# A change to a kernel

A Trainium2 kernel in raw Bass for eight cores. Each change is traced through the code before it is run; then its result is given, and at the end why.

## The inputs

From the reference program:

~~~python
kernel_name = 'mk_prb_d2_jaxref_r4_139f95'
~~~

The reference program's inputs, by name, type and shape, before any split over the cores:

~~~text
L0_attn_x: float32 [4, 1024, 256]
L0_attn_W_qkv: float32 [256, 768]
L0_attn_b_qkv: float32 [768]
L0_attn_W_out: float32 [256, 256]
L0_attn_b_out: float32 [256]
L0_ffn_Wq: float32 [256, 256]
L0_ffn_routers: float32 [255, 256]
L0_ffn_leaf_keys: float32 [256, 256]
L0_ffn_leaf_values: float32 [256, 256]
L0_ffn_Wout_w: float32 [256, 256]
L0_ffn_Wout_b: float32 [256]
L1_attn_W_kqv: float32 [256, 768]
L1_attn_b_kqv: float32 [768]
L1_attn_W_o: float32 [256, 256]
L1_attn_b_o: float32 [256]
L1_ffn_router_w: float32 [256, 8]
L1_ffn_gate_w: float32 [8, 256, 256]
L1_ffn_up_w: float32 [8, 256, 256]
L1_ffn_down_w: float32 [8, 256, 256]
L1_ffn_shared_gate_w: float32 [256, 512]
L1_ffn_shared_up_w: float32 [256, 512]
L1_ffn_shared_down_w: float32 [512, 256]
~~~

## The kernel

This version passes the check below. Parts that the changes do not touch are left out, as marked.

~~~python
from contextlib import ExitStack
import concourse.bass as bass
from concourse import mybir
F32 = mybir.dt.float32
BF16 = mybir.dt.bfloat16
F32R = mybir.dt.float32r
ACT = mybir.ActivationFunctionType
ALU = mybir.AluOpType
AX = mybir.AxisListType
P = 128
B, T, D = 4, 1024, 256
CORES = 8
PER_SEQ = CORES // B
TB = T // P
OWN = TB // PER_SEQ
C = OWN * P
KD = D // P
H, DK = 16, 16
NODE, DEPTH = 255, 8
E, ES = 8, 2
EA = E + ES
FF = 256
EPS = 1e-5
SCALE = 1.0 / DK ** 0.5
NEG = -1.0e30
LOWEST = -3.0e38
G4 = 4
NG = H // G4
RUNS = [(3, 0, 0), (2, 0, 1), (1, 0, 2)]
PART_AT = ((0, 1, 2), (2, 1, 0))
ROWS = sum(n for n, _, _ in RUNS) * DK
MAXR = 3
TG = 8
GT = P // TG
Q4 = 4
UT = P // Q4
CH = 2
NCH = TB // CH
CT_ = CH * P
ROWS_0 = ROWS + TG
MX = GT * MAXR
ROWS_1 = ROWS + MAXR + OWN
KQ_UNITS = [(0, 0), (2, 0), (0, 1), (1, 0), (3, 0), (1, 1)]
A_UNITS = [(hh, i, part) for hh in range(G4) for i in range(OWN) for part in range((2 * (i + 1) * P + C - 1) // C)]
NU = len(A_UNITS)
NQ = 2 * EA
SHARED = 2 * ES
D_LAG = 3
WW = 3
NHS, NHR = 3, 3
GU = 3
ACC, CTX_BANK = 3, 5
OUT_BANK = 6
BANKS_ALONE, BANKS_BESIDE, BANKS_LAST, BANKS_END = (4, 5, 6, 7, 0, 1, 2, 3), (5, 6, 7), (4, 6, 7), (4,)
class Steps:
    def __init__(self, eng, sem):
        self.eng, self.sem, self.n = eng, sem, 0
    def did(self, instruction):
        instruction.then_inc(self.sem, 1)
        self.n += 1
        self.eng.wait_ge(self.sem, self.n)
def spread(main, other):
    merged, k = [], 0
    for i, item in enumerate(main):
        merged += [item] * (item is not None)
        upto = len(other) * (i + 1) // len(main)
        merged += other[k:upto]
        k = upto
    return merged
def key_tile(j):
    return 2 * (j % OWN) + j // OWN
def a_width(i, part):
    return min(C, 2 * (i + 1) * P - part * C)
def slot(i):
    order = []
    def of(kind, j, quads=False):
        if 0 <= j < TB:
            order.extend([(kind, 0, Q4 * j + b) for b in range(Q4)] if quads else [(kind, 0, j)])
# ... lines 79 to 110 left out
    order = []
# ... lines 112 to 123 left out
def keys_order():
    order = [e for u in range(len(KQ_UNITS)) for e in [("KQ", 0, u)] + [("KS", 0, u - 1)] * (u > 0)]
    order += [("V", 0, 0), ("KS", 0, len(KQ_UNITS) - 1)]
    return order + [("V", 0, j) for j in range(1, TB)]
def find_max(g):
    order, of_head = [], NU // G4
    for u in range(NU):
        hh, k = divmod(u, of_head)
        order.append(("A", g, u))
        if k in (2, 4) and hh == 2:
            order.append(("NT", g, k // 2 - 1))
        if k == of_head - 1 and hh % 2:
            order.append(("N", g, hh // 2))
    return order + [("NT", g, 2), ("NT", g, 3)]
LEAD = 8
OUTPUT = [[("O1", 0, 0), ("O2", 0, 0)], [], [("O3", 0, 0)], [("O4", 0, n) for n in range(OWN)]]
LOAD = (45, 45, 36, 36, 25, 25, 15, 15)
def attention_order():
    steps = [(g, t) for g in range(NG) for t in range(TB)]
    maxima = [e for g in range(1, NG) for e in find_max(g)]
    per_group, at = len(maxima) // (NG - 1), LEAD
    order, end = [("S0", 0, 0), ("S1", 0, 0)] + [("YT", 0, j) for j in range(OWN)], []
    for k, (g, t) in enumerate(steps):
        upto = min(len(maxima), LEAD + per_group * g + per_group * sum(LOAD[:t + 1]) // sum(LOAD))
        found, at = maxima[at:upto], max(at, upto)
        cut = [len(found) * m // 4 for m in range(5)]
        main = [(e, *steps[k + 1]) for e in ("S0", "S1") if k + 1 < len(steps)] + [("PV", g, t)]
        to = order if g < NG - 1 else end
        for m in range(4):
            to += found[cut[m]:cut[m + 1]] + main[m:m + 1]
        if t == 1 and g > 0:
            to.append(("CT", g - 1, 0))
        if t == TB - 1:
            to.append(("CE", g, 0))
        if g == NG - 1 and 2 <= t < 2 + len(OUTPUT):
            to += OUTPUT[t - 2]
    end += [("CT", NG - 1, 0), ("O1", 0, 1), ("O2", 0, 1), ("O3", 0, 1)] + [("O4", 0, OWN + n) for n in range(OWN)]
    return order, end
def orders():
    first = range(CH)
    enter = lambda tiles: [(e, 0, j) for e in ("norm0", "turn0") for j in tiles]
    low = lambda tiles: [("low0", 0, j) for j in tiles]
    alone = enter(first) + [("weights0", 0, 0)] + low(first) + [("weights0", 0, 1)]
    alone += [("qk0", 0, 0), ("qk0", 0, 1), ("split0", 0, 0), ("split0", 0, 1), ("weights0", 0, 2)] + [("stack0", 0, j) for j in first]
    alone += [("vg0", 0, 0), ("tree0", 0, 0), ("vload0", 0, 0), ("stats0", 0, 1)] + enter(range(CH, 2 * CH)) + low(range(CH, 2 * CH))
    for i in range(OWN + 2):
        alone += slot(i) + ([("wload", 0, 0)], [("wload", 0, 1)], [], [], [], [])[i]
        if i >= WW:
            n = i - WW
            alone += [("wload", 0, n + 1)] * (n > 0) + [("WH", 0, n), ("WL", 0, n)]
    alone.insert(alone.index(("exp0", 0, Q4)), ("weights0", 0, 3))
    rest = [e for i in range(OWN + 2, TB + 3) for event in slot(i)
            for e in [event] + [None] * (3 if i > TB and event[0] in ("ctx0", "clow0", "add0", "norm1", "turn1") else 0)]
    cut = rest.index(("low1", 0, OWN - 1)) + 7
    alone += rest[:cut] + [("logits", 0, 0)]
    beside = rest[cut:]
    experts, end = expert_order(), 5
    lead = find_max(1)[:LEAD]
    beside = spread(beside + keys_order() + find_max(0), experts[:-end]) + spread(lead, experts[-end:])
    return alone, beside, *attention_order()
ALONE, BESIDE, LAST, END = orders()
ORDER = ALONE + BESIDE + LAST + END
LAST_READ = {"turn0": "xlow_ready", "qk0": "qk_whole", "vg0": "tanh_done", "max0": "m0_maxed", "negT0": "nr0_ready",
             "exp0": "e0_ready", "pv0": "c0_evac", "leafT0": "llow_ready", "out0": "x2_done",
             "turn1": "blow_ready1", "logits": "lg_evac", "routeT": "cmbT_ready", "KQ": "kq_evac", "V": "v_evac",
             "A": "a_maxed", "NT": "nr_ready", "YT": "y_added", "CT": "cn_done", "O1": "wolow_ready"}
PER_GROUP = {"A": NU, "NT": G4, "CT": 1}
KEPT = {("G", 0, 0): [0], ("U", 0, 0): [1], ("G", 0, 1): [2], ("D", 0, 0): range(ACC, ACC + KD), ("PV", 0, 0): [CTX_BANK],
        ("O3", 0, 0): [OUT_BANK, OUT_BANK + 1]}
def share_banks():
    bank, before, last = {}, {}, {}
    for part, ring in ((ALONE, BANKS_ALONE), (BESIDE, BANKS_BESIDE), (LAST, BANKS_LAST), (END, BANKS_END)):
        turn = 0
        for event in part:
            if event[0] in LAST_READ:
                bank[event] = ring[turn % len(ring)]
                turn += 1
                before[event] = [last[bank[event]]] if bank[event] in last else []
                last[bank[event]] = event
            elif event in KEPT:
                before[event] = [last[n] for n in KEPT[event] if n in last]
    return bank, before
BANK, BANK_BEFORE = share_banks()
def build(nc, x, rows, w_qkv, b_qkv, w_out, b_out0, wq, routersT, leafT, woutT, wout_b, w_kqv, b_kqv, b_cols, w_o,
          b_o, router_w, w_gate, w_up, w_down, out):
    ctx = ExitStack()
    with ctx:
        def sb(name, shape, dt=F32):
            return ctx.enter_context(nc.sbuf_tensor(name, shape, dt))
        xs = sb("xs", [P, TB, D])
        w1_r = sb("w1_r", [P, 2, KD, 3 * D], F32R)
        wo_r = sb("wo_r", [P, 2, KD, D], F32R)
# ... lines 216 to 219 left out
        BV0, BOUT, BV, BO = 0, D, 2 * D, 3 * D
        ones_r = sb("ones_r", [P, P], F32R)
        bcols = sb("bcols", [P, 4 * KD])
        ident = sb("ident", [P, P])
# ... lines 224 to 240 left out
        rc = sb("rc", [P, NG, OWN, G4])
        LG = sb("LG", [P, OWN, E])
        LP = sb("LP", [P, OWN, E])
        CMB = sb("CMB", [P, OWN, E])
# ... lines 245 to 248 left out
        AREA = 40224
# ... lines 250 to 252 left out
        def take(shape, dt=F32, rows=P):
            words = 1
            for n in shape:
                words *= n
            if dt == BF16:
                words //= 2
            pieces.append(nc.alloc_sbuf_tensor_at(f"piece{len(pieces)}", [rows, *shape], dt, offset=base + 4 * free[0]))
            free[0] += (words + 7) // 8 * 8
            assert free[0] <= AREA, free[0]
            return pieces[-1][(slice(None),) * (1 + len(shape))]
# ... lines 263 to 282 left out
        KS = [take([G4, T], BF16) for _ in range(2)]
        QS = [take([G4, C], BF16) for _ in range(2)]
        vaug = take([TB, H, 32])
        XF = [take([C]) for _ in range(2)]
# ... lines 287 to 295 left out
        HS = [take([C]) for _ in range(NHS)]
        HR = [take([2, C], F32R) for _ in range(NHR)]
# ... lines 298 to 314 left out
        PT = [take([G4, C]) for _ in range(2)]
        ctxN = take([OWN, D])
        CA = take([C])
        cT = [take([2, C], F32R) for _ in range(KD)]
        YT = take([KD, C])
        assert free[0] <= end_at
        PS = ctx.enter_context(nc.psum_tensor("PS", [P, 8, C], F32))
        scr_rows = nc.dram_tensor("scr_rows", rows.shape, BF16).ap()
        scr_qk0 = nc.dram_tensor("scr_qk0", (NCH, 2, CH, Q4, 3, DK, H // KD, KD, UT), BF16).ap()
        scr_v0 = nc.dram_tensor("scr_v0", (2, H, TG, GT, 2 * DK), F32).ap()
        scr_c0 = nc.dram_tensor("scr_c0", (TB, Q4, KD + 1, DK // KD, H, P // Q4), F32).ap()
        scr_k = nc.dram_tensor("scr_k", (KD, 3, DK, H // KD, T), BF16).ap()
        scr_q = nc.dram_tensor("scr_q", (KD, 3, DK, H // KD, C), BF16).ap()
        scr_cmb = nc.dram_tensor("scr_cmb", (E, C), F32).ap()
        scr_own = nc.dram_tensor("scr_own", (2, TG, UT), BF16).ap()
# ... lines 330 to 335 left out
        s = {name: ctx.enter_context(nc.semaphore(name)) for name in (
# ... lines 337 to 356 left out
        def bank_reads(event):
            return [(s[LAST_READ[kind]], g * PER_GROUP.get(kind, 0) + n + 1) for kind, g, n in BANK_BEFORE.get(event, ())]
        def buffer0(j):
            return 1 if j // CH == 1 else 0
        LAST_IN_PLACE = {j: max((b for b in range(j) if (buffer0(b), b % CH) == (buffer0(j), j % CH)), default=None) for j in range(TB)}
        STACK_DMAS = 2 * len(RUNS)
        def tokens(j, n=P):
            return slice(j % OWN * P, j % OWN * P + n)
        def quad_columns(stack_, rows_, u, c):
            j, b = divmod(u, Q4)
            return stack_[buffer0(j)][0:rows_, j % CH, c, :, :].rearrange("p h (t b) -> p b (h t)", b=Q4)[:, b, :]
        def key_columns(part, half_):
            return part.rearrange("p (s c t) -> p s c t", c=2, t=P)[:, :, half_, :]
        in_tiles = lambda a: a.rearrange("p (s t) -> p s t", t=P)
        in_blocks = lambda a: a.rearrange("p (k t) -> p k t", k=KD)
        token_order = lambda a: a.rearrange("p (t c b) -> p c t b", c=Q4, b=Q4)
        by_quarter = lambda k: cS[:, :, k, :].rearrange("p c (t b) -> p c t b", b=Q4)
        output = lambda j, k: PS[:, OUT_BANK + j // 2, j % 2 * D:(j % 2 + 1) * D] if k == 0 else PS[:, j, 0:D]
        in_quads = lambda a: a.rearrange("p (c t) -> p c t", c=Q4)
        block = ctx.enter_context(nc.Block())
        @block.sync
        def _(sp):
            xv = x.rearrange("(n p) d -> p n d", p=P)
            wv = lambda w: w.rearrange("(k p) n -> p k n", p=P)
            row = lambda a: a.rearrange("(o n) -> o n", o=1)
            def load_expert(e):
                if e >= 2:
                    sp.wait_ge(s["elow_done"], e - 1)
                for o, w in enumerate((w_gate, w_up, w_down)):
                    sp.dma_start(raw[e % 2][:, :, o * FF:(o + 1) * FF], wv(w[e])).then_inc(raw_loaded[e % 2], 16)
            def load_runs(dst, keys, part, sem):
                at = 0
                for n, q_part, k_part in RUNS:
                    sp.dma_start(dst[at * DK:(at + n) * DK, :, :], part(k_part if keys else q_part, n)).then_inc(sem, 16)
                    at += n
            def copy_rows(j, sem):
                for stack_ in (QS0, KS0):
                    place, first = (stack_[b][ROWS:ROWS_0, k, :, :, :].rearrange("p c h t -> p (c h t)")
                                    for b, k in ((buffer0(j), j % CH), (0, 0)))
                    sp.dma_start(place, first).then_inc(sem, 16)
            sp.dma_start(xs[:, 0:CH, :], xv[:, 0:CH, :]).then_inc(s["x0_loaded"], 16)
            sp.dma_start(w0_s[:, :, 0:2 * D], wv(w_qkv)[:, :, 0:2 * D]).then_inc(s["w0_loaded"], 16)
            sp.dma_start(bcols[:, :], b_cols).then_inc(s["bcols_loaded"], 16)
            sp.dma_start(w0_s[:, :, 2 * D:3 * D], wv(w_qkv)[:, :, 2 * D:3 * D]).then_inc(s["wv_loaded"], 16)
            sp.dma_start(xs[:, CH:OWN, :], xv[:, CH:OWN, :]).then_inc(s["x1_loaded"], 16)
            for dst, src in ((wq_s, wq), (rT_s, routersT), (lT_s, leafT), (wwT_s, woutT)):
                sp.dma_start(dst, wv(src)).then_inc(s["folds_loaded"], 16)
# ... lines 404 to 407 left out
            for stack_, src in ((QS0, rows_q0), (KS0, rows_k0)):
                to = stack_[0][ROWS:ROWS_0, 0, :, :, :].rearrange("p c h t -> p (c h) t")
                sp.dma_start(to, src.unsqueeze(1).to_broadcast([TG, Q4 * H, UT])).then_inc(s["own_loaded"], 16)
            sp.dma_start(xs[:, OWN:TB, :], xv[:, OWN:TB, :]).then_inc(s["others_loaded"], 16)
            for dst, src in ((wout_s, w_out), (w1_s, w_kqv), (wo_s, w_o), (rw_s[:, :, :], router_w)):
                sp.dma_start(dst, wv(src)).then_inc(s["w_loaded"], 16)
            for kind, g, n in ORDER:
# ... lines 415 to 443 left out
                elif kind == "vg0":
# ... lines 445 to 447 left out
                    else:
                        sp.wait_ge(v0_loaded[n % 2], 16 * (n // 2))
                    sp.dma_start(scr_v0[n % 2, :, :, :, 0:DK].rearrange("g t c d -> (t c) g d"), Vt[n % 2]).then_inc(v0_stored[n % 2], 16)
                elif kind == "vload0":
                    sp.wait_ge(v0_stored[n % 2], 16 * (n // 2 + 1))
# ... lines 453 to 471 left out
                elif kind == "KS" and n in (3, 4) or kind == "YE":
                    for g_ in {3: (0,), 4: (1,), 0: (2, 3)}[n]:
                        sp.wait_ge(s["parts_stored"], 32 * (1 if g_ < 2 else 2))
                        if g_ == 0:
                            sp.wait_ge(s["rows_stored"], 16)
                        if g_ >= 2:
                            sp.wait_ge(s["y_done"], NQ)
                        h0 = g_ % 2 * G4
                        for dst, scr, side in ((KS[g_], scr_k, 1), (QS[g_], scr_q, 0)):
                            part = lambda p, k: scr[g_ // 2, p:p + k, :, h0:h0 + G4, :].rearrange("a d h t -> (a d) h t")
                            load_runs(dst, side == 1, part, stack[g_])
                        for dst, src, w in ((KS[g_], rows_k1, T), (QS[g_], rows_q1, C)):
                            sp.dma_start(dst[ROWS:ROWS_1, :, :], src.unsqueeze(1).to_broadcast([MAXR + OWN, G4, w])).then_inc(stack[g_], 16)
                elif kind == "O4" and n >= OWN:
                    sp.wait_ge(s["wo_added"], n + 1)
                    sp.dma_start(out.rearrange("(n p) d -> p n d", p=P)[:, n - OWN, :], xs[:, n - OWN, :]).then_inc(s["stored"], 16)
            sp.wait_ge(s["stored"], OWN * 16)
        @block.gpsimd
        def _(pool):
            G = nc.gpsimd
            step = Steps(pool, s["p_step"])
            for side in range(2):
                own = flat_in[side * K0 + MAXR * P:(side + 1) * K0].rearrange("(r t g) -> r t g", t=TG, g=GT)
                G.dma_start(scr_own[side].rearrange("r (t b) -> r t b", b=Q4), own[:, :, 0:Q4]).then_inc(s["own_stored"], 16)
            G.dma_start(scr_rows, rows).then_inc(s["rows_stored"], 16)
            G.memset(one[:, :], 1.0)
            step.did(G.memset(half[:, :], -0.5))
            def power(at, n, count):
                pool.wait_ge(s["var_ready"], count)
                G.tensor_tensor(rstd[:, at:at + n], var[:, at:at + n], half[:, 0:n], ALU.pow).then_inc(s["rstd_ready"], 1)
            step.did(G.memset(ident[:, :], 0.0))
            step.did(G.affine_select(out=ident[:, :], in_=ident[:, :], compare_op=ALU.not_equal, fill=1.0,
                                     base=0, pattern=[[-1, P]], channel_multiplier=1))
            G.tensor_scalar(ones_r[:, :], ident[:, :], 0.0, 1.0, ALU.mult, ALU.add).then_inc(s["consts_ready"], 1)
            G.memset(bias_r[:, :].bitcast(F32), 0.0).then_inc(s["zeros_ready"], 1)
            power(0, CH, 1)
# ... lines 508 to 516 left out
            step.did(G.affine_select(out=mask_k[:, :], in_=mask_k[:, :], compare_op=ALU.is_ge, fill=NEG,
                                     base=0, pattern=[[1, P]], channel_multiplier=-1))
            G.tensor_scalar(identb[:, :], ident[:, :], 1.0, None, ALU.mult).then_inc(s["const_done"], 1)
            pool.wait_ge(s["const_done"], 1)
            step.did(G.memset(pick[:, :], 1.0))
# ... lines 522 to 542 left out
            for kind, g, n in ORDER:
# ... lines 544 to 553 left out
                elif kind == "M":
                    h = HS[n % NHS]
                    pool.wait_ge(s["hs_ready"], n + 1)
                    if n < SHARED:
                        G.tensor_scalar(h, h, 0.5, None, ALU.mult).then_inc(s["hf_ready"], 1)
                    else:
                        r = n // 2 - ES
                        if n % 2 == 0:
                            pool.wait_ge(cb_loaded[r % 2], 16 * (r // 2 + 1))
                        G.tensor_tensor(h, h, cb[r % 2], ALU.mult).then_inc(s["hf_ready"], 1)
                elif kind == "X":
                    pool.wait_ge(s["hhigh_ready"], n + 1)
# ... lines 566 to 568 left out
                elif kind == "KQ" and n == 0:
                    pool.wait_ge(s["x2_done"], TB)
                    G.memset(vaug[:, :, :, DK:32], 1.0).then_inc(s["aug_ready"], 1)
        @block.vector
        def _(dve):
            V = nc.vector
            step = Steps(dve, s["d_step"])
            def low(to, whole, high):
                return V.tensor_tensor(to, whole, high.bitcast(F32), ALU.subtract)
            def variances(tile0, at, n):
                for j in range(n):
                    i = V.bn_stats(st[:, at + j, :], xs[:, tile0 + j, :])
                step.did(i)
                for j in range(n):
                    i = V.bn_aggr(mv[:, at + j, :], st[:, at + j, :])
                step.did(i)
                V.tensor_scalar(var[:, at:at + n], mv[:, at:at + n, 1], EPS, None, ALU.add).then_inc(s["var_ready"], 1)
# ... lines 586 to 590 left out
            def normed(to, j, at):
                return V.tensor_scalar(to, xs[:, j, :], mv[:, at:at + 1, 0], rstd[:, at:at + 1], ALU.subtract, ALU.mult)
            def negated_parts(nm_, rest, to):
                step.did(V.tensor_scalar(to[0], nm_, -1.0, None, ALU.mult))
                step.did(V.scalar_tensor_tensor(rest, nm_, -1.0, to[0], ALU.mult, ALU.subtract))
                step.did(V.tensor_copy(to[1], rest))
                return V.tensor_tensor(to[2], rest, to[1], ALU.subtract)
# ... lines 598 to 614 left out
            for kind, g, n in ORDER:
# ... lines 616 to 648 left out
                elif kind == "weights0" and n == 2:
                    dve.wait_ge(s["high_done"], 4)
                    low(rq_r[:, 1, :, :], PS[:, 0:2, 0:D], rq_r[:, 0, :, :])
                    low(lw_r[:, 1, :, :], PS[:, 2:4, 0:D], lw_r[:, 0, :, :]).then_inc(s["low_done"], 1)
                elif kind == "weights0":
                    for m, (r, w) in enumerate(((wout_r, wout_s), (w1_r[:, :, :, :], w1_s), (wo_r[:, :, :, :], wo_s),
# ... lines 655 to 668 left out
                elif kind == "ctx0":
# ... lines 670 to 672 left out
                    V.tensor_tensor(c_[:, :, 0:KD, :], c_[:, :, 0:KD, :], c_[:, :, KD, :].unsqueeze(2).to_broadcast([P, Q4, KD, P // Q4]),
                                    ALU.mult).then_inc(s["cx_ready"], 1)
                elif kind == "clow0":
                    dve.wait_ge(s["cxhigh_ready"], n + 1)
# ... lines 677 to 683 left out
                elif kind == "add0":
                    dve.wait_ge(s["out_done"], n + 1)
                    V.tensor_tensor(xs[:, n, :], PS[:, BANK["out0", 0, n], 0:D], xs[:, n, :], ALU.add).then_inc(s["x2_done"], 1)
                elif kind == "stats1":
                    dve.wait_ge(s["x2_done"], n + 1)
# ... lines 689 to 700 left out
                elif kind == "M":
                    h = HS[n % NHS]
                    dve.wait_ge(s["th_ready"], n + 1)
                    V.scalar_tensor_tensor(h, h, 1.0, PS[:, 2 * n % GU, :], ALU.add, ALU.mult).then_inc(s["gated"], 1)
                    dve.wait_ge(s["gated"], n + 1)
                    dve.wait_ge(s["gu_done"], 2 * n + 2)
                    V.tensor_tensor(h, h, PS[:, (2 * n + 1) % GU, :], ALU.mult).then_inc(s["hs_ready"], 1)
                elif kind == "WL" and n >= WW:
                    dve.wait_ge(s["ehigh_done"], n + 1)
                    dve.wait_ge(s["elow_done"], n)
                    low(ww[n % WW][:, 1, :, :], raw[n % 2], ww[n % WW][:, 0, :, :]).then_inc(s["elow_done"], 1)
                elif kind == "YT":
                    dve.wait_ge(s["yT_done"], n + 1)
                    V.tensor_tensor(xs[:, n, :], PS[:, BANK[event], 0:D], xs[:, n, :], ALU.add).then_inc(s["y_added"], 1)
                elif kind == "KS":
                    blk, half_ = KQ_UNITS[n]
# ... lines 717 to 731 left out
                elif kind == "N":
                    dve.wait_ge(s["a_maxed"], g * NU + (n + 1) * (NU // 2))
                    if g > 0:
                        dve.wait_ge(s["nsT_done"], (g - 1) * G4 + 2 * n + 2)
                    of = slice(2 * n, 2 * n + 2)
                    step.did(V.tensor_reduce(nm[:, of, :], nmp[:, of, :, :], AX.X, ALU.max))
                    negated_parts(nm[:, of, :], nmr[:, of, :], [ns[:, of, :, r] for r in range(MAXR)]).then_inc(s["ns_ready"], 1)
                elif kind == "CT":
                    dve.wait_ge(s["ctxT_done"], g + 1)
                    got = PS[:, BANK[event], :].rearrange("p (q h e) -> p q h e", q=OWN, h=G4)
                    step.did(V.reciprocal(rc[:, g, :, :], got[:, :, :, DK]))
                    V.tensor_tensor(ctxN[:, :, g * G4 * DK:(g + 1) * G4 * DK].rearrange("p q (h d) -> p q h d", d=DK),
                                    got[:, :, :, 0:DK], rc[:, g, :, :].unsqueeze(3).to_broadcast([P, OWN, G4, DK]),
                                    ALU.mult).then_inc(s["cn_done"], 1)
                elif kind == "O2":
                    dve.wait_ge(s["wohigh_ready"], n + 1)
                    low(cT[n][:, 1, :], PS[:, BANK["O1", 0, n], :], cT[n][:, 0, :]).then_inc(s["wolow_ready"], 1)
                elif kind == "O4":
                    j = n % OWN
                    if n < OWN:
                        dve.wait_ge(s["wo_done"], 2 * (j // 2) + 2)
                        dve.wait_ge(s["y_added"], j + 1)
                    else:
                        dve.wait_ge(s["wo_done"], n + 1)
                        dve.wait_ge(s["wo_added"], j + 1)
                    V.tensor_tensor(xs[:, j, :], output(j, n // OWN), xs[:, j, :], ALU.add).then_inc(s["wo_added"], 1)
        @block.scalar
        def _(act):
            A = nc.scalar
            def spread_weights(r):
                src = scr_cmb[r:r + 1, :].partition_broadcast(P).rearrange("p o t -> p (o t)")
                act.dma_start(cb[r % 2], src).then_inc(cb_loaded[r % 2], 16)
            act.wait_ge(s["w0_loaded"], 16)
            A.copy(w0_r[:, 0, :, 0:2 * D], w0_s[:, :, 0:2 * D]).then_inc(s["high_done"], 1)
            for kind, g, n in ORDER:
                event = (kind, g, n)
                if kind == "turn0":
                    act.wait_ge(s["xT_done"], n + 1)
                    A.copy(xb[:, n // OWN, 0, :, tokens(n)], in_blocks(PS[:, BANK[event], 0:D])).then_inc(s["xhigh_ready"], 1)
                elif kind == "qk0":
                    ch, side = divmod(n, 2)
# ... lines 773 to 786 left out
                elif kind == "weights0" and n == 1:
                    act.wait_ge(s["wv_loaded"], 16)
                    A.copy(w0_r[:, 0, :, 2 * D:3 * D], w0_s[:, :, 2 * D:3 * D]).then_inc(s["high_done"], 1)
                    act.wait_ge(s["bsum_ready"], 1)
                    act.wait_ge(s["zeros_ready"], 1)
                    A.copy(bias_r[0:1, :], braw[:, 0:4 * D]).then_inc(s["high_done"], 1)
                elif kind == "weights0" and n == 2:
                    act.wait_ge(s["fold_done"], 1)
                    A.copy(rq_r[:, 0, :, :], PS[:, 0:2, 0:D])
                    A.copy(lw_r[:, 0, :, :], PS[:, 2:4, 0:D]).then_inc(s["high_done"], 1)
                elif kind == "weights0" and n == 3:
                    act.wait_ge(s["w_loaded"], 4 * 16)
                    for r, w in ((wout_r, wout_s), (w1_r[:, :, :, :], w1_s), (wo_r[:, :, :, :], wo_s),
                                 (rw_r[:, :, :, :], rw_s[:, :, :])):
                        A.copy(r[:, 0, :, :], w).then_inc(s["high_done"], 1)
                elif kind == "vg0":
                    act.wait_ge(s["proj_done"], n + 1)
                    if n >= 2:
                        act.wait_ge(v0_stored[n % 2], 16 * (n // 2))
                    if n >= 1:
                        act.wait_ge(s["leaf_ready"], n)
                    A.copy(Vt[n % 2], PS[:, BANK[event], 0:D].rearrange("p (h d) -> p h d", d=DK)).then_inc(s["v0_ready"], 1)
                    A.activation(gates[:, 0:NODE], PS[:, BANK[event], D:D + NODE], ACT.Tanh, scale=0.5).then_inc(s["tanh_done"], 1)
                    act.wait_ge(s["tanh_done"], n + 1)
                    A.activation(gates[:, 0:NODE], gates[:, 0:NODE], ACT.Copy, scale=0.5, bias=0.5).then_inc(s["gate_ready"], 1)
                elif kind == "negT0":
                    act.wait_ge(s["n0T_done"], n + 1)
                    if n >= 2:
                        act.wait_ge(s["e0_scored"], Q4 * (n - 1))
                    A.copy(nrT[n % 2], PS[:, BANK[event], 0:P]).then_inc(s["nr0_ready"], 1)
                elif kind == "exp0":
                    j, b = divmod(n, Q4)
# ... lines 819 to 822 left out
                elif kind == "pv0":
# ... lines 824 to 829 left out
                    for c in range(Q4):
                        act.dma_start(scr_c0[n, c].rearrange("q d h t -> (q d) (h t)"),
                                      CA0[32 * c:32 * c + (KD + 1) * DK // KD, :, :].rearrange("p h t -> p (h t)")).then_inc(c0_stored[n % 2], 16)
                elif kind == "ctx0":
                    act.wait_ge(s["cx_ready"], n + 1)
# ... lines 835 to 839 left out
                elif kind == "leafT0":
                    act.wait_ge(s["lT_done"], n + 1)
                    if n >= 2:
                        act.wait_ge(s["out_done"], n - 1)
                    A.copy(clT[n % 2][:, 0, KD:2 * KD, :], in_blocks(PS[:, BANK[event], 0:D])).then_inc(s["lhigh_ready"], 1)
                elif kind == "WH":
                    act.wait_ge(raw_loaded[n % 2], 48 * (n // 2 + 1))
                    if n == WW - 1:
                        act.wait_ge(s["bias_ready"], 16)
                    elif n >= WW:
                        act.wait_ge(s["y_done"], 2 * (n - WW) + 2)
                    A.copy(ww[n % WW][:, 0, :, :], raw[n % 2]).then_inc(s["ehigh_done"], 1)
                elif kind == "turn1":
                    act.wait_ge(s["lnT_done"], n + 1)
                    A.copy(xb[:, n // OWN, 0, :, tokens(n)], in_blocks(PS[:, BANK[event], 0:D])).then_inc(s["bhigh_ready"], 1)
                elif kind == "logits":
                    act.wait_ge(s["lg_done"], 1)
                    A.copy(LG[:, :, :], PS[:, BANK[event], 0:OWN * E].rearrange("p (j e) -> p j e", e=E)).then_inc(s["lg_evac"], 1)
                elif kind == "route":
                    act.wait_ge(s["lshifted"], 1)
# ... lines 860 to 872 left out
                elif kind == "X":
                    act.wait_ge(s["hf_ready"], n + 1)
                    if n >= NHR:
                        act.wait_ge(s["y_done"], n - NHR + 1)
                    A.copy(HR[n % NHR][:, 0, :], HS[n % NHS]).then_inc(s["hhigh_ready"], 1)
                    r = n // 2 - ES
                    if n % 2 == 1 and 0 <= r and r + 2 < E:
                        spread_weights(r + 2)
                elif kind == "YE":
                    act.wait_ge(s["y_done"], NQ)
                    A.copy(YT, PS[:, ACC:ACC + KD, :]).then_inc(s["y_evac"], 1)
                elif kind == "KQ":
                    blk, half_ = KQ_UNITS[n]
# ... lines 886 to 894 left out
                    else:
                        to, whole = partsQ[:, blk - KD, 0, :], PS[:, BANK[event], :]
                    A.activation(to, whole, ACT.Identity, bias=bias).then_inc(s["kq_evac"], 1)
                elif kind == "V":
                    act.wait_ge(s["v_done"], n + 1)
                    act.wait_ge(s["aug_ready"], 1)
                    A.copy(vaug[:, key_tile(n), :, 0:DK],
                           PS[:, BANK[event], 0:D].rearrange("p (h d) -> p h d", d=DK)).then_inc(s["v_evac"], 1)
                elif kind == "NT":
                    act.wait_ge(s["nsT_done"], g * G4 + n + 1)
                    A.copy(QS[g][ROWS:ROWS + MAXR, n, :], PS[ROWS:ROWS + MAXR, BANK[event], :]).then_inc(s["nr_ready"], 1)
                elif kind in ("S0", "S1"):
                    p, w = int(kind[1]), C - n // 2 * P
                    if p == 0 and g * TB + n >= 2:
                        act.wait_ge(s["pv_done"], g * TB + n - 1)
                    act.wait_ge(s["s_scored"], 2 * (g * TB + n) + p + 1)
                    A.activation(PT[n % 2][:, 2 * p:2 * p + 2, 0:w], PS[:, 2 * p:2 * p + 2, 0:w], ACT.Exp,
                                 scale=SCALE).then_inc(s["p_ready"], 1)
                elif kind == "CE":
                    act.wait_ge(s["pv_done"], (g + 1) * TB)
                    if g > 0:
                        act.wait_ge(s["ctxT_done"], g)
                    A.copy(CA, PS[:, CTX_BANK, :]).then_inc(s["c_evac"], 1)
                elif kind == "O1":
                    act.wait_ge(s["woT_done"], n + 1)
                    A.copy(cT[n][:, 0, :], PS[:, BANK[event], :]).then_inc(s["wohigh_ready"], 1)
        @block.tensor
        def _(pe):
            M = nc.tensor
            def three(to, left, right, start, stop=True, blocks=range(KD)):
                passes = [(k, a, z) for k in blocks for a, z in ((0, 0), (0, 1), (1, 0))]
                for n, (k, a, z) in enumerate(passes):
                    last = M.matmul(to, left(a, k), right(z, k), start=start and n == 0, stop=stop and n + 1 == len(passes))
                return last
            def bias(to, at, n):
                M.matmul(to, ones_r[:, 0:P], bias_r[:, at:at + n], start=True, stop=False)
            pe.wait_ge(s["consts_ready"], 1)
            for kind, g, n in ORDER:
# ... lines 933 to 1012 left out
                elif kind == "out0":
# ... lines 1014 to 1019 left out
                    three(to, lambda a, k: clT[n % 2][:, a, k, :], lambda z, k: wout_r[:, z, k, :], False, stop=False)
                    three(to, lambda a, k: clT[n % 2][:, a, KD + k, :], lambda z, k: lw_r[:, z, k, :], False).then_inc(s["out_done"], 1)
                elif kind in ("G", "U"):
                    e, f = divmod(n, 2)
# ... lines 1024 to 1064 left out
                elif kind == "V":
# ... lines 1066 to 1068 left out
                    three(to, lambda a, k: xb[:, n // OWN, a, k, tokens(n)],
                          lambda z, k: w1_r[:, z, k, 2 * D:3 * D], False).then_inc(s["v_done"], 1)
                elif kind == "A":
                    hh, i, part = A_UNITS[n]
                    w = a_width(i, part)
                    if n == 0:
                        pe.wait_ge(stack[g], 16 * (2 * len(RUNS) + 2))
                        pe.wait_ge(s["const_done"], 1)
                    own = 2 * i * P - part * C
# ... lines 1078 to 1089 left out
                elif kind in ("S0", "S1"):
                    p, q0 = int(kind[1]), n // 2 * P
                    if n == 0:
                        pe.wait_ge(s["nr_ready"], g * G4 + 2 * p + 2)
                        if g == 0 and p == 0:
                            pe.wait_ge(s["hs_ready"], NQ)
                            pe.wait_ge(s["y_evac"], 1)
                    if 2 * (g * TB + n) + p >= 2:
                        pe.wait_ge(s["p_ready"], 2 * (g * TB + n) + p - 1)
                    own = n % 2 == 0
                    for hh in (2 * p, 2 * p + 1):
                        last = M.matmul(PS[:, hh, 0:C - q0], KS[g][0:ROWS_1, hh, n * P:(n + 1) * P], QS[g][0:ROWS_1, hh, q0:C],
                                        start=True, stop=not own)
                        if own:
                            last = M.matmul(PS[:, hh, 0:P], identb[:, :], mask_k[:, :], start=False, stop=True)
                    last.then_inc(s["s_scored"], 1)
                elif kind == "PV":
                    q0 = n // 2 * P
                    pe.wait_ge(s["p_ready"], 2 * (g * TB + n) + 2)
                    if n == 0:
                        pe.wait_ge(s["v_evac"], TB)
                        if g > 0:
                            pe.wait_ge(s["c_evac"], g)
                    for hh in range(G4):
                        last = M.matmul(PS[32 * hh:32 * hh + 32, CTX_BANK, q0:C], vaug[:, n, g * G4 + hh, :],
                                        PT[n % 2][:, hh, 0:C - q0], start=n == 0, stop=n == TB - 1)
                    last.then_inc(s["pv_done"], 1)
                elif kind == "CT":
                    pe.wait_ge(s["c_evac"], g + 1)
                    for j in range(OWN):
                        last = M.transpose(PS[:, BANK[event], j * P:(j + 1) * P], CA[:, j * P:(j + 1) * P], ident[:, :])
                    last.then_inc(s["ctxT_done"], 1)
                elif kind == "O1":
                    pe.wait_ge(s["cn_done"], NG // KD * (n + 1))
                    for j in range(OWN):
                        last = M.transpose(PS[:, BANK[event], j * P:(j + 1) * P], ctxN[:, j, n * P:(n + 1) * P], ident[:, :])
                    last.then_inc(s["woT_done"], 1)
                elif kind == "O3":
                    pe.wait_ge(s["wolow_ready"], n + 1)
                    if n > 0:
                        pe.wait_ge(s["p_ready"], 2 * NG * TB)
                    for j in range(OWN):
                        if n == 0:
                            bias(output(j, n), BO, D)
                        three(output(j, n), lambda a, k: cT[k][:, a, j * P:(j + 1) * P], lambda z, k: wo_r[:, z, k, :], n > 0,
                              blocks=[n]).then_inc(s["wo_done"], 1)
            pe.wait_ge(s["wo_added"], KD * OWN)
def kernel(**inputs):
    import numpy as np
    import concourse.bacc as bacc
    from concourse.bass_utils import run_bass_kernel_spmd
    a = {k: np.asarray(v) for k, v in inputs.items()}
    blocks = lambda w: np.stack([w[:, i * FF:(i + 1) * FF] for i in range(ES)])
    qkv = a["L0_attn_W_qkv"].reshape(D, H // 2, 2, 3, DK)
    b_qkv = a["L0_attn_b_qkv"].reshape(1, H // 2, 2, 3, DK)
    parted = lambda w: np.concatenate([w[:, :, :, i].transpose(0, 2, 3, 1).reshape(len(w), D) for i in range(2)]
                                      + [w[:, :, :, 2].reshape(len(w), D)], axis=1)
    by_dim = lambda w: w.reshape(len(w), KD, H // KD, DK).transpose(0, 1, 3, 2).reshape(len(w), D)
    kqv, b_kqv = a["L1_attn_W_kqv"], a["L1_attn_b_kqv"]
    same = {
        "w_qkv": parted(qkv), "b_qkv": parted(b_qkv)[0],
        "w_out": a["L0_attn_W_out"].reshape(H, DK, D).transpose(1, 0, 2).reshape(D, D), "b_out0": a["L0_attn_b_out"],
        "wq": a["L0_ffn_Wq"], "routersT": np.pad(a["L0_ffn_routers"].T, ((0, 0), (0, 1))), "leafT": a["L0_ffn_leaf_values"].T,
        "woutT": a["L0_ffn_Wout_w"].T, "wout_b": a["L0_ffn_Wout_b"],
        "w_kqv": np.concatenate([by_dim(kqv[:, :D]), by_dim(kqv[:, D:2 * D]), kqv[:, 2 * D:]], axis=1), "b_kqv": b_kqv,
        "b_cols": np.concatenate([parted(b_qkv)[0, :2 * D], by_dim(b_kqv[None, :D])[0], by_dim(b_kqv[None, D:2 * D])[0]]).reshape(4 * KD, P).T,
        "w_o": a["L1_attn_W_o"], "b_o": a["L1_attn_b_o"], "router_w": a["L1_ffn_router_w"],
        "w_gate": np.concatenate([blocks(a["L1_ffn_shared_gate_w"]), a["L1_ffn_gate_w"]]),
        "w_up": np.concatenate([blocks(a["L1_ffn_shared_up_w"]), a["L1_ffn_up_w"]]),
        "w_down": np.concatenate([a["L1_ffn_shared_down_w"].reshape(ES, FF, D), a["L1_ffn_down_w"]]),
    }
    mark = lambda hit: hit.astype(np.float32)
    eights, tiles, pairs = np.arange(P) // GT, np.arange(T) // P, np.arange(C) // P
    own_token = mark(np.arange(TG)[:, None] == eights)
    other_tile = mark(2 * np.arange(OWN)[:, None] + 1 == tiles)
    of_pair = mark(np.arange(OWN)[:, None] == pairs)
    x = a["L0_attn_x"].reshape(B, OWN, PER_SEQ, P, D)
    laid = []
    for core in range(CORES):
        seq, h = divmod(core, PER_SEQ)
        mine = np.concatenate([x[seq, :, h], x[seq, :, 1 - h]]).reshape(T, D)
        rows = np.concatenate([r.ravel() for r in (
            np.ones((MAXR, P), np.float32), own_token,
            np.zeros((MAXR, P), np.float32), np.where(own_token > 0, np.float32(0), np.float32(NEG)),
            np.ones((MAXR, T), np.float32), other_tile,
            np.zeros((MAXR, C), np.float32), np.where((of_pair > 0) & (h == 0), np.float32(NEG), np.float32(0)))])
        laid.append({k: np.ascontiguousarray(v) for k, v in {"x": mine, "rows": rows.reshape(P, -1), **same}.items()})
    nc = bacc.Bacc("TRN2", target_bir_lowering=False, num_devices=CORES)
    aps = [nc.dram_tensor(f"in_{k}", v.shape, mybir.dt.from_np(v.dtype), kind="ExternalInput").ap() for k, v in laid[0].items()]
    out = nc.dram_tensor("out_0", (C, D), F32, kind="ExternalOutput").ap()
    build(nc, *aps, out)
    r = run_bass_kernel_spmd(nc, [{f"in_{k}": v for k, v in m.items()} for m in laid], core_ids=list(range(CORES)))
    whole = np.empty((B, OWN, PER_SEQ, P, D), np.float32)
    for core in range(CORES):
        seq, h = divmod(core, PER_SEQ)
        whole[seq, :, h] = r.results[core]["out_0"].reshape(OWN, P, D)
    return whole.reshape(B, T, D)
~~~

## The check

Each version is built for the chip and then run in the instruction-level simulator with its race detector on. The run must end, and the outputs must be finite and agree with the reference within bounds. A version can fail by a data race, a semaphore race, a deadlock, NaN or inf, wrong values, a read of memory that it has not written, or a refusal by the build. The simulator fills memory that was never written with NaN and refuses most reads of bytes that still belong to an earlier tile.

## Change 1, to the kernel above

~~~diff
--- before.py
+++ after.py
@@ -50,7 +50,6 @@
 NHS, NHR = 3, 3
 GU = 3
 ACC, CTX_BANK = 3, 5
-OUT_BANK = 6
 BANKS_ALONE, BANKS_BESIDE, BANKS_LAST, BANKS_END = (4, 5, 6, 7, 0, 1, 2, 3), (5, 6, 7), (4, 6, 7), (4,)
 class Steps:
     def __init__(self, eng, sem):
@@ -136,7 +135,12 @@
             order.append(("N", g, hh // 2))
     return order + [("NT", g, 2), ("NT", g, 3)]
 LEAD = 8
-OUTPUT = [[("O1", 0, 0), ("O2", 0, 0)], [], [("O3", 0, 0)], [("O4", 0, n) for n in range(OWN)]]
+LASTG = NG - 1
+BATCH = (range(0, OWN - 1), range(OWN - 1, OWN))
+CUT = BATCH[1][0] * P
+OUTPUT = {2: [("O1", 0, 0)], 5: [("CEq", 0, 0)], 6: [("CTq", 0, 0)], 7: [("O1q", 0, 0)]}
+AFTER = [("CEq", 0, 1), ("O3q", 0, 0), ("CTq", 0, 1), ("O3q", 0, 1), ("O1q", 0, 1), ("O3q", 0, 2), ("O3q", 0, 3)]
+CTXQ_BANK, TURN_BANK, CROSS_BANK, OUT_BANKS = (5, 6), (7, 3), (4, 4), (0, 1, 2, 7)
 LOAD = (45, 45, 36, 36, 25, 25, 15, 15)
 def attention_order():
     steps = [(g, t) for g in range(NG) for t in range(TB)]
@@ -153,12 +157,11 @@
             to += found[cut[m]:cut[m + 1]] + main[m:m + 1]
         if t == 1 and g > 0:
             to.append(("CT", g - 1, 0))
-        if t == TB - 1:
+        if t == TB - 1 and g < LASTG:
             to.append(("CE", g, 0))
-        if g == NG - 1 and 2 <= t < 2 + len(OUTPUT):
-            to += OUTPUT[t - 2]
-    end += [("CT", NG - 1, 0), ("O1", 0, 1), ("O2", 0, 1), ("O3", 0, 1)] + [("O4", 0, OWN + n) for n in range(OWN)]
-    return order, end
+        if g == LASTG:
+            to += OUTPUT.get(t, [])
+    return order, end + AFTER
 def orders():
     first = range(CH)
     enter = lambda tiles: [(e, 0, j) for e in ("norm0", "turn0") for j in tiles]
@@ -189,7 +192,7 @@
              "A": "a_maxed", "NT": "nr_ready", "YT": "y_added", "CT": "cn_done", "O1": "wolow_ready"}
 PER_GROUP = {"A": NU, "NT": G4, "CT": 1}
 KEPT = {("G", 0, 0): [0], ("U", 0, 0): [1], ("G", 0, 1): [2], ("D", 0, 0): range(ACC, ACC + KD), ("PV", 0, 0): [CTX_BANK],
-        ("O3", 0, 0): [OUT_BANK, OUT_BANK + 1]}
+        ("PV", LASTG, 0): [CTXQ_BANK[1]], ("CTq", 0, 0): [TURN_BANK[0]]}
 def share_banks():
     bank, before, last = {}, {}, {}
     for part, ring in ((ALONE, BANKS_ALONE), (BESIDE, BANKS_BESIDE), (LAST, BANKS_LAST), (END, BANKS_END)):
@@ -371,7 +374,8 @@
         in_blocks = lambda a: a.rearrange("p (k t) -> p k t", k=KD)
         token_order = lambda a: a.rearrange("p (t c b) -> p c t b", c=Q4, b=Q4)
         by_quarter = lambda k: cS[:, :, k, :].rearrange("p c (t b) -> p c t b", b=Q4)
-        output = lambda j, k: PS[:, OUT_BANK + j // 2, j % 2 * D:(j % 2 + 1) * D] if k == 0 else PS[:, j, 0:D]
+        output = lambda j: PS[:, OUT_BANKS[j], 0:D]
+        columns = lambda b: slice(BATCH[b][0] * P, (BATCH[b][-1] + 1) * P)
         in_quads = lambda a: a.rearrange("p (c t) -> p c t", c=Q4)
         block = ctx.enter_context(nc.Block())
         @block.sync
@@ -482,9 +486,9 @@
                             load_runs(dst, side == 1, part, stack[g_])
                         for dst, src, w in ((KS[g_], rows_k1, T), (QS[g_], rows_q1, C)):
                             sp.dma_start(dst[ROWS:ROWS_1, :, :], src.unsqueeze(1).to_broadcast([MAXR + OWN, G4, w])).then_inc(stack[g_], 16)
-                elif kind == "O4" and n >= OWN:
+                elif kind == "O3q":
                     sp.wait_ge(s["wo_added"], n + 1)
-                    sp.dma_start(out.rearrange("(n p) d -> p n d", p=P)[:, n - OWN, :], xs[:, n - OWN, :]).then_inc(s["stored"], 16)
+                    sp.dma_start(out.rearrange("(n p) d -> p n d", p=P)[:, n, :], xs[:, n, :]).then_inc(s["stored"], 16)
             sp.wait_ge(s["stored"], OWN * 16)
         @block.gpsimd
         def _(pool):
@@ -743,18 +747,23 @@
                     V.tensor_tensor(ctxN[:, :, g * G4 * DK:(g + 1) * G4 * DK].rearrange("p q (h d) -> p q h d", d=DK),
                                     got[:, :, :, 0:DK], rc[:, g, :, :].unsqueeze(3).to_broadcast([P, OWN, G4, DK]),
                                     ALU.mult).then_inc(s["cn_done"], 1)
-                elif kind == "O2":
-                    dve.wait_ge(s["wohigh_ready"], n + 1)
-                    low(cT[n][:, 1, :], PS[:, BANK["O1", 0, n], :], cT[n][:, 0, :]).then_inc(s["wolow_ready"], 1)
-                elif kind == "O4":
-                    j = n % OWN
-                    if n < OWN:
-                        dve.wait_ge(s["wo_done"], 2 * (j // 2) + 2)
-                        dve.wait_ge(s["y_added"], j + 1)
-                    else:
-                        dve.wait_ge(s["wo_done"], n + 1)
-                        dve.wait_ge(s["wo_added"], j + 1)
-                    V.tensor_tensor(xs[:, j, :], output(j, n // OWN), xs[:, j, :], ALU.add).then_inc(s["wo_added"], 1)
+                elif kind == "CTq":
+                    dve.wait_ge(s["ctxT_done"], LASTG + n + 1)
+                    q, q0, qs = BATCH[n], BATCH[n][0], slice(BATCH[n][0], BATCH[n][-1] + 1)
+                    got = PS[:, TURN_BANK[n], columns(n)].rearrange("p (q h e) -> p q h e", q=len(q), h=G4)
+                    step.did(V.reciprocal(rc[:, LASTG, qs, :], got[:, :, :, DK]))
+                    V.tensor_tensor(ctxN[:, qs, LASTG * G4 * DK:].rearrange("p q (h d) -> p q h d", d=DK), got[:, :, :, 0:DK],
+                                    rc[:, LASTG, qs, :].unsqueeze(3).to_broadcast([P, len(q), G4, DK]), ALU.mult).then_inc(s["cn_done"], 1)
+                elif kind == "O1":
+                    dve.wait_ge(s["wohigh_ready"], 1)
+                    low(cT[0][:, 1, :], PS[:, BANK[event], :], cT[0][:, 0, :]).then_inc(s["wolow_ready"], 1)
+                elif kind == "O1q":
+                    dve.wait_ge(s["wohigh_ready"], n + 2)
+                    low(cT[1][:, 1, columns(n)], PS[:, CROSS_BANK[n], columns(n)], cT[1][:, 0, columns(n)]).then_inc(s["wolow_ready"], 1)
+                elif kind == "O3q":
+                    dve.wait_ge(s["wo_done"], n + 1)
+                    dve.wait_ge(s["y_added"], n + 1)
+                    V.tensor_tensor(xs[:, n, :], output(n), xs[:, n, :], ALU.add).then_inc(s["wo_added"], 1)
         @block.scalar
         def _(act):
             A = nc.scalar
@@ -915,9 +924,17 @@
                     if g > 0:
                         act.wait_ge(s["ctxT_done"], g)
                     A.copy(CA, PS[:, CTX_BANK, :]).then_inc(s["c_evac"], 1)
+                elif kind == "CEq":
+                    act.wait_ge(s["pv_done"], LASTG * TB + 2 * BATCH[n][-1] + 2)
+                    if n == 0:
+                        act.wait_ge(s["ctxT_done"], LASTG)
+                    A.copy(CA[:, columns(n)], PS[:, CTXQ_BANK[n], columns(n)]).then_inc(s["c_evac"], 1)
                 elif kind == "O1":
-                    act.wait_ge(s["woT_done"], n + 1)
-                    A.copy(cT[n][:, 0, :], PS[:, BANK[event], :]).then_inc(s["wohigh_ready"], 1)
+                    act.wait_ge(s["woT_done"], 1)
+                    A.copy(cT[0][:, 0, :], PS[:, BANK[event], :]).then_inc(s["wohigh_ready"], 1)
+                elif kind == "O1q":
+                    act.wait_ge(s["woT_done"], n + 2)
+                    A.copy(cT[1][:, 0, columns(n)], PS[:, CROSS_BANK[n], columns(n)]).then_inc(s["wohigh_ready"], 1)
         @block.tensor
         def _(pe):
             M = nc.tensor
@@ -1110,30 +1127,44 @@
                         pe.wait_ge(s["v_evac"], TB)
                         if g > 0:
                             pe.wait_ge(s["c_evac"], g)
-                    for hh in range(G4):
-                        last = M.matmul(PS[32 * hh:32 * hh + 32, CTX_BANK, q0:C], vaug[:, n, g * G4 + hh, :],
-                                        PT[n % 2][:, hh, 0:C - q0], start=n == 0, stop=n == TB - 1)
+                    pieces_ = [(CTX_BANK, q0, C, TB)]
+                    if g == LASTG:
+                        pieces_ = [(CTXQ_BANK[0], q0, CUT, TB - 2)] * (q0 < CUT) + [(CTXQ_BANK[1], CUT, C, TB)]
+                    for bank, q_from, q_to, steps in pieces_:
+                        for hh in range(G4):
+                            last = M.matmul(PS[32 * hh:32 * hh + 32, bank, q_from:q_to], vaug[:, n, g * G4 + hh, :],
+                                            PT[n % 2][:, hh, q_from - q0:q_to - q0], start=n == 0, stop=n == steps - 1)
                     last.then_inc(s["pv_done"], 1)
                 elif kind == "CT":
                     pe.wait_ge(s["c_evac"], g + 1)
                     for j in range(OWN):
                         last = M.transpose(PS[:, BANK[event], j * P:(j + 1) * P], CA[:, j * P:(j + 1) * P], ident[:, :])
                     last.then_inc(s["ctxT_done"], 1)
+                elif kind == "CTq":
+                    pe.wait_ge(s["c_evac"], LASTG + n + 1)
+                    if n == 1:
+                        pe.wait_ge(s["p_ready"], 2 * NG * TB)
+                    for j in BATCH[n]:
+                        last = M.transpose(PS[:, TURN_BANK[n], j * P:(j + 1) * P], CA[:, j * P:(j + 1) * P], ident[:, :])
+                    last.then_inc(s["ctxT_done"], 1)
                 elif kind == "O1":
-                    pe.wait_ge(s["cn_done"], NG // KD * (n + 1))
+                    pe.wait_ge(s["cn_done"], NG // KD)
                     for j in range(OWN):
-                        last = M.transpose(PS[:, BANK[event], j * P:(j + 1) * P], ctxN[:, j, n * P:(n + 1) * P], ident[:, :])
+                        last = M.transpose(PS[:, BANK[event], j * P:(j + 1) * P], ctxN[:, j, 0:P], ident[:, :])
                     last.then_inc(s["woT_done"], 1)
-                elif kind == "O3":
+                elif kind == "O1q":
+                    pe.wait_ge(s["cn_done"], LASTG + n + 1)
                     pe.wait_ge(s["wolow_ready"], n + 1)
-                    if n > 0:
-                        pe.wait_ge(s["p_ready"], 2 * NG * TB)
-                    for j in range(OWN):
-                        if n == 0:
-                            bias(output(j, n), BO, D)
-                        three(output(j, n), lambda a, k: cT[k][:, a, j * P:(j + 1) * P], lambda z, k: wo_r[:, z, k, :], n > 0,
-                              blocks=[n]).then_inc(s["wo_done"], 1)
-            pe.wait_ge(s["wo_added"], KD * OWN)
+                    for j in BATCH[n]:
+                        last = M.transpose(PS[:, CROSS_BANK[n], j * P:(j + 1) * P], ctxN[:, j, P:2 * P], ident[:, :])
+                    last.then_inc(s["woT_done"], 1)
+                elif kind == "O3q":
+                    pe.wait_ge(s["wolow_ready"], 2 if n in BATCH[0] else 3)
+                    pe.wait_ge(s["p_ready"], 2 * NG * TB)
+                    bias(output(n), BO, D)
+                    three(output(n), lambda a, k: cT[k][:, a, n * P:(n + 1) * P], lambda z, k: wo_r[:, z, k, :],
+                          False).then_inc(s["wo_done"], 1)
+            pe.wait_ge(s["wo_added"], OWN)
 def kernel(**inputs):
     import numpy as np
     import concourse.bacc as bacc
~~~

### Trace

1. Hunks in order.
   - `OUT_BANK` goes. `LASTG`=3, `BATCH`=(0..2),(3), and `CUT`=384 arrive, with banks CTXQ (5,6), TURN (7,3), CROSS (4,4) and OUT (0,1,2,7).
   - The order drops O2/O4, the last CT and the last CE. It gains CEq, CTq, O1q and O3q.
   - KEPT: ("PV",3,0) on bank 6 and ("CTq",0,0) on bank 7 replace O3.
   - SP: the store is keyed on O3q.
   - DVE: CTq, O1, O1q, O3q. ACT: CEq, O1, O1q. PE: PV split, CTq, O1, O1q, O3q, and a final wait of OWN.

2. Event order for g=3. Everything goes to `end`. PV t=0, then t=1: CT(2); t=2: O1; t=5: CEq0; t=6: CTq0; t=7: O1q0. Then CEq1, O3q0, CTq1, O3q1, O1q1, O3q2, O3q3. Each step also carries S0/S1 for t+1 before its PV. All maxima for g<4 are consumed by g=2: `upto` at g=2,t=7 is min(len, 8+3*per_group).

3. Does a ring event take bank 6 or 7 while PV(3) or CTq0 holds it? END's ring is `(4,)`, and only CT(2) and O1 in END are ring kinds (CTq, O1q and O3q are not in LAST_READ). So banks 6 and 7 are untouched by the ring after LAST. The prior users are found by `[last[n] for n in KEPT[event] if n in last]`. The PE code that applies `bank_reads` is in left-out lines; it served KEPT events generically through `BANK_BEFORE`. Nothing printed makes it kind-specific.

4. PV pieces. n=0: q0=0, pieces (5,0,384,6) and (6,384,512,8), PT slices 0:384 and 384:512. n=3: q0=128, (5,128,384), PT 0:256, then (6), PT 256:384. n=5: q0=256, PT 0:128 with stop since 5==6-1, and bank 6 with PT 128:256. n=6,7: `q0 < CUT` is false, so only bank 6, PT 0:128; the exp width is C-3*128=128. Every slice lies within written PT. Does `start` clear another group's bits? Each head writes its own 32-partition quadrant, and the two pieces sit in different banks, so each `first_mm` zero region holds one group. The Trainium skill's PSUM page gives that region as bank by written quadrants.

5. Bank 5 at n=0: `c_evac` >= 3, with CE for g=0,1,2 giving 3. The reader is finished.

6. CEq waits. n=0: 24+2*2+2=30, which is PV(3,5) complete; no later PV touches bank 5, so ACT reads it while PE writes bank 6, a different bank. n=1: 24+6+2=32, all PV. CA is overwritten by CEq0: `ctxT_done` >= 3 means CT(2) has read it. CEq1 has no such wait, but it follows CEq0 on ACT after that wait was met, and it writes columns 384:512 while CTq0 reads only 0:384.

7. Counters.
   - c_evac: 3, then CEq 4, 5; PE's CTq waits 4, 5.
   - ctxT_done: CT 3, CTq 4, 5; DVE waits `LASTG + n + 1` = 4, 5.
   - cn_done: 3, then 4, 5; O1q waits 4, 5.
   - woT_done and wohigh_ready: 1 (O1), 2, 3; waits are 1 and n+2.
   - wolow_ready: 1, 2, 3; O1q on PE waits n+1, and O3q waits 2 or 3.
   - wo_done and wo_added: 1..4; waits n+1, final 4.
   - stored: 4*16=64, as SP expects.
   
   Each of these is incremented by one engine in order, so no wait is met by a foreign increment.

8. Bank 4 holds CT(2), O1, O1q0 and O1q1. O1's ring wait is cn_done 3. O1q0 waits `wolow_ready` >= 1, so DVE has finished reading O1's output, and that op itself waited for ACT's copy. O1q1 waits >= 2, the same for O1q0. This matters although the columns are disjoint, since collisions go by bank; the wait closes it.

9. Banks 0..3 and 7. Could CTq1's transpose into bank 3, or O3q0..2 into 0,1,2, meet an exp still reading scores? Both wait `p_ready` >= 2*4*8=64, and S0/S1 make exactly 64 increments, so the last exp has finished. O3q3 in bank 7 follows CTq0's DVE read: PE waited cn_done 4 in O1q0. Each O3q has its own bank, so DVE's add from bank 0 runs beside PE on banks 3 and 1.

10. Removed waits. O3's split accumulation is gone; each O3q now starts with `bias(..., start=True)` followed by six matmuls with start False, in one bank. The add waits `y_added` >= n+1 and is the sole output add, so the second `wo_added` wait is unneeded.

11. Data before reads. O1q0 transposes ctxN[:, 0..2, 128:256]: columns 128:192 come from CT(2), 192:256 from CTq0; cn_done 4 covers both. O1q1 uses tile 3, cn_done 5. O1 reads columns 0:128, groups 0 and 1, under cn_done >= 2, while CTq writes from 192 up. O3q 0..2 read cT[1] columns 0:384, written high by ACT and low by DVE at wolow 2; O1q1 then writes 384:512, disjoint. cT[0] is whole at wolow 1. CTq DVE shapes: 384 = 3*4*32 and 128 = 1*4*32, `got` [P,len,4,16] against rc broadcast; `step.did` waits between reciprocal and multiply. One PSUM input per op, F32 results, legal.

12. Could the queues block each other? PE at CTq0 (t=6) needs CEq0. On ACT that precedes S0(3,7)? ACT's list is S0(6), S1(6), CEq0, S0(7), S1(7), and CEq0 needs PV(3,5), already issued on PE before S0(7). PE's O1q0 needs CTq0 and O1 on DVE, both earlier there. After that, ACT has O1q0 then CEq1; PE has O3q0 (needs DVE O1q0), CTq1 (needs CEq1), O3q1, O1q1 (needs DVE CTq1, placed after O3q0 only). DVE O3q1 needs PE O3q1, before O1q1. O3q3 needs wolow 3, from DVE O1q1, which precedes O3q2 there. No cycle.

13. Names: `columns`, `output` and `LASTG` are defined before use. CTXQ_BANK and TURN_BANK precede KEPT. `event` is in scope on DVE and ACT, where the old code used it. No SBUF grows.

14. No fault was found. The riskiest new access is PV(3,0) writing bank 6, formerly a ring bank; `("PV", LASTG, 0): [CTXQ_BANK[1]]` closes it, with END's ring confined to bank 4. The forecast is that the version passes, with a small remainder for the left-out lines.

Verdict before the run: it passes the check (chance of passing: 88 in 100).

### Result

The version passed the check. It also gave the right result on a Trainium2 chip.

## Why change 1 passed

A near version failed with a data race:

~~~text
PsumBankConflict: PSUM bank conflict (core 0): Activation READ(PS) and the earlier PE WRITE(PS) both use PSUM bank 5, partitions 0-31, and nothing orders them: the earlier instruction is PE instruction #1893 and engine Activation is only synchronized with PE instructions through #1892.
Prior Instruction I-5110 :  PE Matmult wait:S[p_ready]>=56 out=[dt.float32@PS_set+2688:[[4096, 32], [1, 384]]] in=[dt.float32@piece78_127_set:[[2048, 128], [1, 384]], dt.float32@piece42_91_set+1920:[[4096, 128], [1, 32]]] start_tensor_calc=False stop_tensor_calc=False tile_size=(128, 32) tile_position=(0, 0) 
[cut]
~~~

From that version to this one (the hunks that bear on the fault; 8 others are left out):

~~~diff
--- before.py
+++ after.py
@@ -138,8 +137,9 @@
 LEAD = 8
 LASTG = NG - 1
-OUTPUT = {2: [("O1", 0, 0)], 3: [("O3", 0, 0), ("CEq", 0, 0), ("CEq", 0, 1)],
-          4: [("CTq", 0, 0), ("CTq", 0, 1)], 5: [("O1q", 0, 0), ("O1q", 0, 1), ("CEq", 0, 2)],
-          6: [("O3q", 0, 0), ("O3q", 0, 1), ("CTq", 0, 2)], 7: [("O1q", 0, 2), ("CEq", 0, 3)]}
-AFTER = [("CTq", 0, 3), ("O3q", 0, 2), ("O1q", 0, 3), ("O3q", 0, 3)]
+BATCH = (range(0, OWN - 1), range(OWN - 1, OWN))
+CUT = BATCH[1][0] * P
+OUTPUT = {2: [("O1", 0, 0)], 5: [("CEq", 0, 0)], 6: [("CTq", 0, 0)], 7: [("O1q", 0, 0)]}
+AFTER = [("CEq", 0, 1), ("O3q", 0, 0), ("CTq", 0, 1), ("O3q", 0, 1), ("O1q", 0, 1), ("O3q", 0, 2), ("O3q", 0, 3)]
+CTXQ_BANK, TURN_BANK, CROSS_BANK, OUT_BANKS = (5, 6), (7, 3), (4, 4), (0, 1, 2, 7)
 LOAD = (45, 45, 36, 36, 25, 25, 15, 15)
 def attention_order():
@@ -927,8 +926,8 @@
                     A.copy(CA, PS[:, CTX_BANK, :]).then_inc(s["c_evac"], 1)
                 elif kind == "CEq":
-                    act.wait_ge(s["pv_done"], LASTG * TB + 2 * n + 2)
+                    act.wait_ge(s["pv_done"], LASTG * TB + 2 * BATCH[n][-1] + 2)
                     if n == 0:
                         act.wait_ge(s["ctxT_done"], LASTG)
-                    A.copy(CA[:, n * P:(n + 1) * P], PS[:, CTX_BANK, n * P:(n + 1) * P]).then_inc(s["c_evac"], 1)
+                    A.copy(CA[:, columns(n)], PS[:, CTXQ_BANK[n], columns(n)]).then_inc(s["c_evac"], 1)
                 elif kind == "O1":
                     act.wait_ge(s["woT_done"], 1)
@@ -1129,7 +1128,11 @@
                         if g > 0:
                             pe.wait_ge(s["c_evac"], g)
-                    for hh in range(G4):
-                        last = M.matmul(PS[32 * hh:32 * hh + 32, CTX_BANK, q0:C], vaug[:, n, g * G4 + hh, :],
-                                        PT[n % 2][:, hh, 0:C - q0], start=n == 0, stop=n == TB - 1)
+                    pieces_ = [(CTX_BANK, q0, C, TB)]
+                    if g == LASTG:
+                        pieces_ = [(CTXQ_BANK[0], q0, CUT, TB - 2)] * (q0 < CUT) + [(CTXQ_BANK[1], CUT, C, TB)]
+                    for bank, q_from, q_to, steps in pieces_:
+                        for hh in range(G4):
+                            last = M.matmul(PS[32 * hh:32 * hh + 32, bank, q_from:q_to], vaug[:, n, g * G4 + hh, :],
+                                            PT[n % 2][:, hh, q_from - q0:q_to - q0], start=n == 0, stop=n == steps - 1)
                     last.then_inc(s["pv_done"], 1)
                 elif kind == "CT":
~~~

The easiest place to break is the early copy of the last group's context out of PSUM while PE is still accumulating later columns. In the near version `A.copy(CA[:, n * P:(n + 1) * P], PS[:, CTX_BANK, n * P:(n + 1) * P])` read bank 5 while PV went on writing the same bank.

The message's matmult waits `p_ready>=56`, so 2*(8*3+3)+2 = 56 and it is PV(3,3). Its offset 2688 is 5*512+128 with 384 columns, that is 128:512 of bank 5. The ACT read is CEq 0: its wait `LASTG * TB + 2 * n + 2` = 26 covers only PV(3,1), and it follows PV(3,3) in the order, while CEq 1's wait of 28 already covers PV(3,3). Columns 0:128 and 128:512 are disjoint. The rule, given by the message and by the Trainium skill's PSUM page, is that different engines must not touch one bank and quadrant at once, whatever the columns.

Here `pieces_` sends columns 0:384 to bank 5 and 384:512 to bank 6. Bank 5 is written last at n=5, because `q0 < CUT` fails at n=6. `act.wait_ge(s["pv_done"], LASTG * TB + 2 * BATCH[n][-1] + 2)` gives 30 for CEq 0, which is PV(3,5), and 32 for CEq 1. The PV pieces that PE issues after that go only to bank 6, beside the bank 5 read.

The trace in hindsight. The forecast was right. Steps 4 and 6 decide it: bank 5 ends at PV(3,5), CEq 0 waits for 30, and later PV pieces go to bank 6. One false reason, in step 7: "Each of these is incremented by one engine in order" includes `stored`, which output DMAs raise, and these need not finish in order. SP is still safe because it waits for the full 4*16 = 64. The other counts recompute: 64 `p_ready` increments, `c_evac` and `ctxT_done` up to 5, `wolow_ready` up to 3. Step 3 rested on left-out PE lines that apply `bank_reads`; the pass settles that doubt for the simulator, and the chip's result was right too. Step 14 ranked bank 6's entry as riskiest; the near version failed at the read that step 6 closes.

To carry over. When a change copies part of a PSUM accumulator out before the accumulation ends, check that the copy's wait covers the last matmul before it into that whole bank and quadrant, not only into the copied columns, and that any later matmul there waits for the copy. If later columns must go on accumulating during the copy, check that they are in another bank or quadrant.
